# A change to a kernel

A Trainium2 kernel in raw Bass. Each change is traced through the code before it is run; then its result is given, and at the end why.

## The inputs

From the reference program:

~~~python
kernel_name = 'mk_xattn_ffn_d1_seqx_r4_23e59d'
~~~

The reference program's inputs, by name, type and shape:

~~~text
x: float32 [8, 256, 256]
ctx_768: float32 [8, 256, 192]
L0_xattn_Wq: float32 [256, 256]
L0_xattn_Wk: float32 [256, 192]
L0_xattn_Wv: float32 [256, 192]
L0_xattn_Wo: float32 [256, 256]
L0_xattn_bo: float32 [256]
L0_ffn_gw: float32 [256, 32]
L0_ffn_gb: float32 [32]
L0_ffn_w1: float32 [32, 256, 128]
L0_ffn_b1: float32 [32, 128]
L0_ffn_w3: float32 [32, 256, 128]
L0_ffn_b3: float32 [32, 128]
L0_ffn_w2: float32 [32, 128, 256]
L0_ffn_b2: float32 [32, 256]
L0_ffn_sw1: float32 [256, 256]
L0_ffn_sb1: float32 [256]
L0_ffn_sw3: float32 [256, 256]
L0_ffn_sb3: float32 [256]
L0_ffn_sw2: float32 [256, 256]
L0_ffn_sb2: float32 [256]
~~~

## The kernel

This version passes the check below. Parts that the changes do not touch are left out, as marked.

~~~python
from contextlib import ExitStack
import concourse.bass as bass
from concourse import mybir
F32 = mybir.dt.float32
F32R = mybir.dt.float32r
BF16 = mybir.dt.bfloat16
I32 = mybir.dt.int32
U16 = mybir.dt.uint16
U32 = mybir.dt.uint32
ALU = mybir.AluOpType
ACT = mybir.ActivationFunctionType
X = mybir.AxisListType.X
P = 128
BATCHES, LQ, D = 8, 256, 256
DKV = 192
HEADS, HD = 4, 64
TOKENS = BATCHES * LQ
TPB = LQ // P
TILES = TOKENS // P
KD = D // P
KC = DKV // 2
EXPERTS, INTER, TOPK = 32, 128, 4
GROUPS, GSIZE, TOPG = 8, 4, 4
SHARED = 2 * INTER
KS = SHARED // P
EPS = 1e-5
REGION = P + TOKENS
DISPATCH_ROWS = EXPERTS * REGION
ROW = D + 2 * EXPERTS
UNROLL = 6
HALF_STEP = UNROLL // 2
SLOT_TILES = -(-((TOKENS * TOPK + EXPERTS * (P - 1)) // P) // UNROLL) * UNROLL
LAST = SLOT_TILES // UNROLL - 1
LEAST = -(-(TOKENS * TOPK // P) // UNROLL) - 2
OUT_ROWS = TOKENS
SHARES = TOPK * TOKENS
IDLE = HALF_STEP - 1
GROUPED = (4, 4, 4, 2, 1, 1)
HALVES = 2
HALF = TILES // HALVES
SIXTH = 10923
MARK = 9.0
ABSENT = -5.0
PAD = EXPERTS // 2
WHOLE = 3
STEP_COUNT = 25
BODIES = SLOT_TILES // UNROLL
WORD_MAX = 0x7FFF7FFF
RSQRT_MAGIC = 0x5F3759DF
class Steps:
    def __init__(self, eng, sem):
        self.eng, self.sem, self.base, self.n, self.at = eng, sem, 0, 0, {}
    def body(self, base):
        self.base, self.n, self.at = base, 0, {}
    def did(self, ins, name):
        ins.then_inc(self.sem, 1)
        self.n += 1
        self.at[name] = self.n
    def count(self, name):
        return self.base + self.at[name]
    def need(self, name):
        self.eng.wait_ge(self.sem, self.count(name))
    def need_apart(self, name, other):
        nth = self.count(name)
        if not isinstance(nth, int):
            nth = self.eng.snap(self.eng.to_reg(nth), min_val=1)
        self.eng.wait_ge(other, 1)
        self.eng.wait_ge(self.sem, nth)
def spread(ap, axis, n):
    ap = ap.unsqueeze(axis)
    shape = list(ap.shape)
    shape[axis] = n
    return ap.to_broadcast(shape)
def product3(pe, y, stationary, moving, start, stop):
    for n, (w, x) in enumerate(((0, 0), (0, 1), (1, 0))):
        ins = pe.matmul(y, stationary[w], moving[x], start=start and n == 0, stop=stop and n == 2)
    return ins
def run_slots(eng, steps, slot, begin=lambda i, final=0: None):
    more, whole = steps
    assert LEAST * UNROLL >= 8
    begin(0)
    for u in range(-2, UNROLL):
        slot(0, u)
    with eng.Fori(1, LAST) as i:
        with eng.If(i < more + LEAST):
            begin(i)
            for u in range(UNROLL):
                slot(i, u)
    begin(more, UNROLL)
    with eng.If(whole < more):
        for u in range(HALF_STEP + 3):
            slot(more, u, HALF_STEP)
    with eng.Else():
        for u in range(UNROLL + 3):
            slot(more, u, UNROLL)
def values(eng, regs, row, last):
    eng.load(regs, row)
    return [eng.snap(r, min_val=0, max_val=last) for r in regs]
def steps_of(eng, steps):
    return [eng.value_load(steps[0:1, n:n + 1], min_val=0, max_val=LAST - LEAST) for n in range(2)]
class TileExperts:
    def __init__(self, eng, words, name, ahead=False):
        self.eng, self.words, self.ahead = eng, words, ahead
        self.at = {n: eng.alloc_register(f"{name}{n + 1}") for n in range(-1, 1 + ahead)}
        self.held = {}
    def move(self, to, of):
        self.eng.reg_mov(self.at[to], self.at[of])
        self.held[to] = self.eng.snap(self.at[to], min_val=0, max_val=WORD_MAX)
    def load(self, to, row):
        self.held[to], = values(self.eng, [self.at[to]], self.words[0:1, bass.ds(row, 1)], WORD_MAX)
    def begin(self, i, final=0):
        row, first = i + LEAST if final else i, isinstance(i, int) and i == 0
# ... lines 113 to 120 left out
    def of(self, u, d):
        n = u + d
        return (self.held[n // UNROLL] >> (16 * (n % UNROLL // 3) + 5 * (n % 3))) & (EXPERTS - 1)
def lies(i, u, d, final):
    return not (isinstance(i, int) and i * UNROLL + u + d < 0) and not (final and u + d >= final)
def ring(i, u, d, final):
    past = LEAST if final else 0
    return i * UNROLL + (past * UNROLL + u + d), (u + d) % UNROLL, i + (past + (u + d) // UNROLL)
def build(nc, a, out):
    with ExitStack() as ctx:
        def sb(name, shape, dt=F32):
            return ctx.enter_context(nc.sbuf_tensor(name, shape, dt))
        places = {}
        def slab(name, size):
            room = sb(name, [P, size])
            places[name] = nc.sbuf_base - 4 * size
            return room
        def within(name, shape, place, first):
            return nc.alloc_sbuf_tensor_at(name, [P, *shape], F32R, offset=places[place] + 4 * first)
        def sem(name):
            return ctx.enter_context(nc.semaphore(name))
        dispatch = nc.dram_tensor("dispatch", [DISPATCH_ROWS + IDLE * P, ROW], F32, kind="Internal").ap()
        shares = nc.dram_tensor("shares", [SHARES + (EXPERTS + IDLE) * P, D], F32, kind="Internal").ap()
        W13 = KD * 2 * INTER
        EC = EXPERTS // BATCHES
        WALL = W13 + D
# ... lines 147 to 163 left out
        PARTS = (0, 32, 64)
        ident = sb("ident", [P, P])
# ... lines 166 to 172 left out
        earlier = sb("earlier", [P, P], BF16)
        ones = sb("ones", [P, P], BF16)
        iota_e = sb("iota_e", [P, EXPERTS])
        region0 = sb("region0", [P, EXPERTS])
# ... lines 177 to 215 left out
        E_X_CHUNKS = -(-UNROLL * ROW // (KD * LQ))
# ... lines 217 to 259 left out
        FILL = 4
        gsum2 = sb("gsum2", [P, TPB, GROUPS + FILL])
        gtop = sb("gtop", [P, TPB, FILL + 8])
        gkept = sb("gkept", [P, TPB, GROUPS + FILL])
        masked = sb("masked", [P, TPB, EXPERTS + FILL])
        top = sb("top", [P, TPB, FILL + 8])
        marked = sb("marked", [P, TPB, EXPERTS + FILL])
        picked = slab("picked", TPB * EXPERTS * 4)
        chosen = sb("chosen", [P, TPB, EXPERTS], BF16)
        base = sb("base", [P, EXPERTS])
        rowof = sb("rowof", [P, TPB, EXPERTS])
        rows_own = sb("rows_own", [P, TPB, EXPERTS])
        rowtop = sb("rowtop", [P, TPB, 8])
        chosenT = sb("chosenT", [EXPERTS, TPB, P], BF16)
        slot_now = sb("slot_now", [P, 2, TPB * TOPK], U32)
        cnt = nc.alloc_sbuf_tensor_at("cnt", [P, 3, PAD + EXPERTS], F32, offset=places["bo"])
        cnti = nc.alloc_sbuf_tensor_at("cnti", [P, EXPERTS], I32, offset=places["bo"] + 4 * 3 * (PAD + EXPERTS))
        cols = nc.alloc_sbuf_tensor_at("cols", [P, 4], F32, offset=places["bo"] + 4 * (3 * PAD + 4 * EXPERTS))
        table = nc.alloc_sbuf_tensor_at("table", [1, 2, P], I32, offset=places["picked"])
        packed = nc.alloc_sbuf_tensor_at("packed", [1, 2 * BODIES + 2], U16, offset=places["picked"])
        begun = nc.alloc_sbuf_tensor_at("begun", [1, 2 * (LAST - LEAST)], F32, offset=places["bo"] + 4 * (3 * PAD + 4 * EXPERTS) + 32)
        begun_sums = sb("begun_sums", [1, 2])
        steps = sb("steps", [1, 2], I32)
        share_tiles = nc.alloc_sbuf_tensor_at("share_tiles", [1, TOPK - 1, UNROLL], F32, offset=places["bo"] + 4 * (3 * PAD + 4 * EXPERTS) + 96)
        sixths = nc.alloc_sbuf_tensor_at("sixths", [1, TOPK - 1, UNROLL], I32, offset=places["bo"] + 4 * (3 * PAD + 4 * EXPERTS) + 192)
        share_landed = nc.alloc_sbuf_tensor_at("share_landed", [1, (TOPK - 1) * UNROLL], I32, offset=places["picked"] + 256)
        packing = sb("packing", [P, 2 * BODIES + 2])
        e_number = nc.alloc_sbuf_tensor_at("e_number", [P, UNROLL], U32, offset=places["work"] + 4 * (2048 + 8))
        psS = ctx.enter_context(nc.psum_tensor("psS", [P, 4, 512], F32))
        psF = ctx.enter_context(nc.psum_tensor("psF", [P, 3, 512], F32))
        psG = ctx.enter_context(nc.psum_tensor("psG", [P, 512], F32))
        names = """x0_in x1_in x2_in xr_in wk_in wv_in wq_in wo_in gate_in bias_in shared_in w_in
            consts v_steps p_steps padding_ready
            norm1 xn_ready xnT_psum xnT_ready q_psum k_psum v_psum q_ready k_ready v_ready
            scores_psum nmax_ready probs_ready prcp_ready wide_ready turned_psum turned_ready pT_psum pT_ready attT_psum
            attT_ready proj_psum bias_split x1_ready xn2_ready xn2T_psum xn2T_ready xn2T_kept
            gate_psum gate_max gate_exp chosen_ready chosenT_psum chosenT_ready rank_psum rank_taken slots_ready
            cw_kept steps_ready table_cols table_psum table_ready padding_in
            sh_psum sh_silu sh_ready cw_copied cwT_psum cwT_ready sh_out_psum sh_added
            wkv_rounded wkv_split ctx_rounded ctx_split
            weights_rounded weights_split chunk_rounded chunk_split hs_split
            ew_ready exT_psum exT_ready eh_psum eg_ready em_ready ey_psum
            meta_copied shares_landed y_summed out_done""".split()
        s = {n: sem(n) for n in names}
        scattered = sem("scattered")
        ctx_in = [sem(f"ctx_in{i}") for i in range(2)]
        stats_ready = [sem(f"stats_ready{j}") for j in range(TPB)]
        rows_in = [sem(f"rows_in{r}") for r in range(UNROLL)]
        ey_ready = [sem(f"ey_ready{r}") for r in range(UNROLL)]
        added = [sem(f"added{r}") for r in range(UNROLL)]
        plane_in = [[sem(f"plane_in{k}_{h}") for h in range(HALVES)] for k in range(TOPK - 1)]
        shares_in = [sem(f"shares_in{g}") for g in range(len(GROUPED))]
        CONSTS = 14
        def wait_apart(eng, semaphore, value):
            eng.wait_ge(s["consts"], 1)
            eng.wait_ge(semaphore, value)
        def shared_bank(c, m):
            if c == 0:
                return psS[:, 0, :] if m else psF[:, 0, :]
            return psS[:, 2 * (c % 2) + m, :]
        def hidden_bank(u):
            return psF[:, 0, 0:2 * P] if u % 3 == 2 else psS[:, 2 + u % 3, 0:2 * P]
        def y_bank(u):
            return psG[:, 0:D] if u % 3 == 0 else psF[:, u % 3, 0:D]
        def proj_bank(b, j):
            last = isinstance(b, int) and b == BATCHES - 1
            return psF[:, 1 if j else 2 if last else 0, 0:D]
        def shares_bank(b):
            last = isinstance(b, int) and b == BATCHES - 1
            return psF[:, 2 if last else 0, :]
        block = ctx.enter_context(nc.Block())
        ds = bass.ds
        MID = (2, BATCHES - 2)
        @block.sync
        def _(sp):
            xv = a["x"].rearrange("(t p) d -> p t d", p=P)
            def context(b, par):
                sp.dma_start(ctx_now[0:KC, par], a["ctxT"][:, :, ds(b * LQ, LQ)]).then_inc(ctx_in[par], 16)
            sp.dma_start(x[:, 0:TPB, :], xv[:, 0:TPB, :]).then_inc(s["x0_in"], 16)
            sp.dma_start(wq, a["wq"]).then_inc(s["wq_in"], 16)
            sp.dma_start(x[:, TPB:2 * TPB, :], xv[:, TPB:2 * TPB, :]).then_inc(s["x1_in"], 16)
            context(1, 1)
            sp.wait_ge(s["wv_in"], 16)
            sp.dma_start(x[:, 2 * TPB:3 * TPB, :], xv[:, 2 * TPB:3 * TPB, :]).then_inc(s["x2_in"], 16)
            sp.dma_start(x[:, 3 * TPB:, :], xv[:, 3 * TPB:, :]).then_inc(s["xr_in"], 16)
            sp.dma_start(bo[:, :], a["bo"].partition_broadcast(P)).then_inc(s["bias_in"], 16)
# ... lines 346 to 353 left out
            def expert_weights(b):
                sp.dma_start(w[:, ds(b * EC, EC), :], a["w"][:, ds(b * EC, EC), :]).then_inc(s["w_in"], 16)
            fronts = dispatch[0:DISPATCH_ROWS].rearrange("(e r) d -> r e d", e=EXPERTS)[0:P]
            def expert_padding(b):
                sp.dma_start(fronts[:, ds(b * EC, EC), :], spread(padding[:, :], 1, EC)).then_inc(s["padding_in"], 16)
            sp.wait_ge(s["padding_ready"], 3)
            idle = dispatch[DISPATCH_ROWS:, :].rearrange("(i p) d -> p i d", p=P)
            sp.dma_start(idle[:, :, 0:D + EXPERTS], spread(padding[:, 0:D + EXPERTS], 1, IDLE)).then_inc(s["padding_in"], 16)
            sp.dma_start(idle[:, :, D + EXPERTS:ROW], idle_index[:, :, :]).then_inc(s["padding_in"], 16)
            expert_padding(0)
            expert_padding(1)
# ... lines 365 to 372 left out
            LATER = EXPERTS - 2
            sp.dma_start(w[:, EXPERTS - 2 * EC:LATER, :], a["w"][:, EXPERTS - 2 * EC:LATER, :]).then_inc(s["w_in"], 16)
            row_regs = [sp.alloc_register(f"row{r}") for r in range(UNROLL)]
            def load(i, past=0, first=0, last=UNROLL - 1):
                rows = values(sp, row_regs[first:last + 1], table[0:1, 1, ds(i * UNROLL + (past * UNROLL + first), last + 1 - first)], DISPATCH_ROWS + (IDLE - 1) * P)
                for r in range(first, last + 1):
                    if not isinstance(i, int):
                        sp.wait_ge(s["meta_copied"], i * UNROLL + (past * UNROLL + r - UNROLL + 1))
                    sp.dma_start(e_x[:, r, :], dispatch[ds(rows[r - first], P), :]).then_inc(rows_in[r], 16)
            sp.wait_ge(s["sh_added"], WHOLE)
            sp.wait_ge(s["weights_split"], 2)
            sp.dma_start(w[:, LATER:, :], a["w"][:, LATER:, :]).then_inc(s["w_in"], 16)
            sp.wait_ge(s["padding_in"], 16 * (BATCHES + 2))
            sp.wait_ge(scattered, 16 * TPB * TOPK * BATCHES)
            sp.wait_ge(s["chunk_split"], E_X_CHUNKS - WHOLE)
            sp.wait_ge(s["table_ready"], 1)
            load(0)
            sp.wait_ge(s["steps_ready"], 1)
            more, whole = steps_of(sp, steps)
            with sp.Fori(1, LAST) as i:
# ... lines 393 to 398 left out
            ov = out.rearrange("(t p) d -> p t d", p=P)
            sp.wait_ge(s["steps_ready"], 2)
            for k in range(TOPK - 1):
                counts = [sp.value_load(share_landed[0:1, n:n + 1], min_val=1, max_val=16 * BODIES) for n in range(k * UNROLL, (k + 1) * UNROLL)]
# ... lines 403 to 408 left out
            for g, n in enumerate(GROUPED):
                sp.dma_start(y_all[:, TOPK - 1, t:t + n, :], sv[TOPK - 1][:, t:t + n, :]).then_inc(shares_in[g], 16)
                t += n
            t = 0
# ... lines 413 to 418 left out
        def _(pool):
# ... lines 420 to 445 left out
            def count(dst, pattern, base, step):
                return pool.iota(dst, pattern=pattern, base=base, channel_multiplier=step, allow_small_or_imprecise_dtypes=True)
            count(iota_e[:, :], [[1, EXPERTS]], 0, 0).then_inc(s["consts"], 1)
            count(region0[:, :], [[REGION, EXPERTS]], P, 0).then_inc(s["consts"], 1)
            count(iota_p[:, :], [[0, 1]], 0, 1).then_inc(s["consts"], 1)
            st.did(count(token[:, 0:1], [[0, 1]], 0, TILES), "token")
# ... lines 452 to 458 left out
            def rest(low, whole, high, done):
                pool.tensor_tensor(low, whole, high.bitcast(F32), ALU.subtract).then_inc(s[done], 1)
            pool.wait_ge(s["wkv_rounded"], 1)
            rest(wk_low[0:KC], wk[0:KC], wk_high[0:KC], "wkv_split")
# ... lines 463 to 485 left out
            def split_chunk(c):
                pool.wait_ge(s["chunk_rounded"], c - WHOLE + 1)
                rest(xn2_low[c % 3][:, :, :], xn2T_all[:, c], xn2_high[c % 3][:, :, :], "chunk_split")
            def scatter(b, par, paced):
                wait_apart(pool, s["slots_ready"], b + 1)
                if b >= 1:
                    pool.wait_ge(scattered, 16 * TPB * TOPK * b)
                for n in range(TPB * TOPK):
                    if n in paced:
                        event, nth = paced[n]
                        wait_apart(pool, s[event], nth)
                    pool.indirect_dma_start(
                        dispatch, bass.IndirectOffsetOnAxis(ap=slot_now[:, par, n:n + 1], axis=0), xn2[:, par, n // TOPK, :], None).then_inc(scattered, 16)
                pool.tensor_copy(cw[:, TPB * b:TPB * b + TPB, 0:EXPERTS], xn2[:, par, :, D:D + EXPERTS]).then_inc(s["cw_kept"], 1)
            def in_step(b):
                if b == BATCHES - 1:
# ... lines 502 to 528 left out
            def nth_of(i, past=0):
                n = i + (past + 1)
                return n if isinstance(i, int) else pool.snap(pool.to_reg(n), min_val=1)
            def combine(u, nth, i=None, past=0):
                if i is not None:
                    ahead = i * UNROLL + (past * UNROLL + u + 2)
                    wait_apart(pool, s["ey_psum"], ahead if isinstance(i, int) else pool.snap(pool.to_reg(ahead), min_val=1))
                wait_apart(pool, ey_ready[u], nth)
                pool.indirect_dma_start(shares, bass.IndirectOffsetOnAxis(ap=e_number[:, u:u + 1], axis=0), e_y[:, u, :],
                                        None).then_inc(added[u], 16)
            def all_added(tiles):
                for r in range(UNROLL):
                    pool.wait_ge(added[r], more * 16 + 16 * (LEAST + (1 if r < tiles else 0)))
            for u in range(UNROLL):
                combine(u, nth_of(0), 0)
            pool.wait_ge(s["steps_ready"], 1)
            more, whole = steps_of(pool, steps)
            with pool.Fori(1, LAST) as i:
# ... lines 547 to 563 left out
        def _(act):
# ... lines 565 to 571 left out
            def norm_out(b):
                act.wait_ge(s["xnT_psum"], b + 1)
                act.activation(xnT, psF[:, 2, :].rearrange("p (k n) -> p k n", k=KD), ACT.Copy).then_inc(s["xnT_ready"], 1)
            def q_out(b):
                act.wait_ge(s["q_psum"], b + 1)
                act.activation(qT, psF[:, 2, :].rearrange("p (k n) -> p k n", k=KD), ACT.Copy,
                               scale=float(HD) ** -0.5).then_inc(s["q_ready"], 1)
            def k_out(b):
                act.wait_ge(s["k_psum"], b + 1)
                act.activation(kT, psF[:, 1, :].rearrange("p (k n) -> p k n", k=KD), ACT.Copy).then_inc(s["k_ready"], 1)
            def v_out(b, par):
                act.wait_ge(s["v_psum"], b + 1)
                act.activation(v_sb[:, par], psF[:, 0, :].rearrange("p (k n) -> p k n", k=2), ACT.Copy).then_inc(s["v_ready"], 1)
            def exps(b, j):
                act.wait_ge(s["nmax_ready"], TPB * b + (j + 1))
                for hp in range(HEADS):
                    ins = act.activation(probs[:, j, hp, :], psS[:, 2 * j + hp // 2, (hp % 2) * LQ:(hp % 2 + 1) * LQ], ACT.Exp,
                                         bias=nmax[:, j, hp:hp + 1], accum_out=psums[:, j, hp:hp + 1])
                ins.then_inc(s["probs_ready"], 1)
            def gate_exps(b):
                act.wait_ge(s["gate_max"], b + 1)
                for j in range(TPB):
                    ins = act.activation(gexp[:, j, :], logit[:, j, :], ACT.Exp, bias=gmax[:, j:j + 1], accum_out=gsum[:, j:j + 1])
                ins.then_inc(s["gate_exp"], 1)
            def probs_out(b, j):
                act.wait_ge(s["pT_psum"], TPB * b + (j + 1))
                act.activation(pT[:, j], psS[:, 2 * j:2 * j + 2, :].rearrange("p t (h q) -> p t h q", h=HEADS), ACT.Copy).then_inc(s["pT_ready"], 1)
            def turned_out(b):
                act.wait_ge(s["turned_psum"], b + 1)
                act.activation(turned, shares_bank(b).rearrange("p (k q) -> p k q", k=KD), ACT.Copy).then_inc(s["turned_ready"], 1)
            def round_context(b, par, nth):
                act.wait_ge(ctx_in[par], 16 * nth)
                act.activation(ctx_high[0:KC, par], ctx_now[0:KC, par], ACT.Copy).then_inc(s["ctx_rounded"], 1)
# ... lines 605 to 647 left out
            def chosen_out(b):
                act.wait_ge(s["chosenT_psum"], b + 1)
                if not isinstance(b, int) or b >= 1:
                    act.wait_ge(s["rank_psum"], b)
                with nc.allow_low_precision("zeros and ones"):
                    act.activation(chosenT[:, :, :], psF[0:EXPERTS, 2, 0:LQ].rearrange("p (t q) -> p t q", t=TPB), ACT.Copy).then_inc(s["chosenT_ready"], 1)
            def norm2_out(b):
                act.wait_ge(s["xn2T_psum"], b + 1)
                act.activation(xn2T, psG[:, :].rearrange("p (k n) -> p k n", k=KD), ACT.Copy).then_inc(s["xn2T_ready"], 1)
            def norm2_keep(b):
                act.wait_ge(s["xn2T_ready"], b + 1)
                act.activation(xn2T_all[:, ds(b, 1), :, :].rearrange("p a k n -> p (a k) n"), xn2T, ACT.Copy).then_inc(s["xn2T_kept"], 1)
            def round_chunk(c):
                act.wait_ge(s["xn2T_kept"], c + 1)
# ... lines 662 to 665 left out
            def weights_now(c):
                act.wait_ge(s["cw_kept"], c + 1)
                if c >= 1:
                    act.wait_ge(s["cwT_psum"], c)
                act.activation(cw_now[:, :, :], cw[:, TPB * c:TPB * c + TPB, :], ACT.Copy).then_inc(s["cw_copied"], 1)
            def weights_out(c):
                act.wait_ge(s["cwT_psum"], c + 1)
                if c >= 1:
                    act.wait_ge(s["sh_out_psum"], c)
                act.activation(cwT[:, :, :], psF[0:EXPERTS + 1, 2, 0:LQ].rearrange("p (t q) -> p t q", t=TPB), ACT.Copy).then_inc(s["cwT_ready"], 1)
            def silu(c, m):
                act.wait_ge(s["sh_psum"], KS * c + (m + 1))
                act.activation(hs[:, c % 2, m, :], shared_bank(c, m)[:, 0:LQ], ACT.Silu, bias=sb13[:, m:m + 1]).then_inc(s["sh_silu"], 1)
# ... lines 679 to 700 left out
            for c in range(BATCHES):
# ... lines 702 to 721 left out
                if c == 5:
                    act.wait_ge(s["table_psum"], 1)
                    act.activation(table[0:1, 1, :], psG[0:1, 0:P], ACT.Copy).then_inc(s["table_ready"], 1)
                    act.activation(packed[0:1, :], psG[0:1, P:P + 2 * BODIES + 2], ACT.Copy).then_inc(s["table_ready"], 1)
            tile_experts = TileExperts(act, packed[0:1, :].bitcast(I32), "act_word")
            def experts(i, u, final=0):
                if lies(i, u, 2, final):
                    t, _, _ = ring(i, u, 2, final)
                    act.wait_ge(s["exT_psum"], t + 1)
                    act.activation(e_xT[:, (u + 2) % 3], psS[:, u % 2, 0:D].rearrange("p (k q) -> p k q", k=KD), ACT.Copy).then_inc(s["exT_ready"], 1)
                if lies(i, u, -1, final):
                    t, r, n = ring(i, u, -1, final)
                    if not isinstance(n, int) or n >= 1:
                        act.wait_ge(added[r], n * 16)
                    own = ds(tile_experts.of(u, -1), 1)
                    act.activation(e_meta[:, r:r + 1], e_weight[:, r, own], ACT.Copy)
                    act.activation(e_number[:, r:r + 1], e_index[:, r, own], ACT.Copy).then_inc(s["meta_copied"], 1)
                if lies(i, u, 0, final):
                    t, _, _ = ring(i, u, 0, final)
                    act.wait_ge(s["eh_psum"], t + 1)
                    act.activation(e_g[:, u % 3, :], hidden_bank(u)[:, 0:P], ACT.Silu,
                                   bias=b13[:, 0, ds(tile_experts.of(u, 0), 1)]).then_inc(s["eg_ready"], 1)
            act.wait_ge(s["table_ready"], 2)
            act.wait_ge(s["w_in"], 16 * (BATCHES + 1))
            act.wait_ge(s["steps_ready"], 1)
            run_slots(act, steps_of(act, steps), experts, tile_experts.begin)
        @block.tensor
        def _(pe):
# ... lines 750 to 762 left out
            def context(b, par):
                return (ctx_high[0:KC, par], ctx_low[0:KC, par]), not (isinstance(b, int) and b == 0)
# ... lines 765 to 862 left out
            def ranks(b):
                pe.wait_ge(s["chosen_ready"], b + 1)
                pe.wait_ge(s["q_ready"], min(b + 4, BATCHES) if isinstance(b, int) else b + 4)
                pe.matmul(psG[:, 0:32], earlier[:, :], chosen[:, 0, :], start=True, stop=True)
                pe.matmul(psG[:, 32:64], earlier[:, :], chosen[:, 1, :], start=True, stop=False)
# ... lines 868 to 873 left out
            def rank_index(b):
                index = psG[:, 128:128 + TPB * EXPERTS]
                pe.matmul(index, same[:, :], token_parts[:, 0:1].to_broadcast([P, TPB * EXPERTS]), start=True, stop=False)
                pe.matmul(index, same[:, :], spread(token_parts[:, ds(TPB * b + 1, TPB)], 2, EXPERTS), start=False, stop=False)
                pe.wait_ge(s["chosenT_ready"], b + 1)
                for j in range(TPB):
                    ins = pe.matmul(index[:, j * EXPERTS:(j + 1) * EXPERTS], chosenT[:, j, :], planes_of[:, :], start=False, stop=j == TPB - 1)
                ins.then_inc(s["rank_psum"], 1)
# ... lines 882 to 982 left out
            step(BATCHES - 1, 1, False, False, True, True)
            last = BATCHES - 1
            for c in range(BATCHES):
                shared_down(c, c % 2)
                if c == 3:
                    ranks(last)
                if c == 1:
                    norm2_T(last, 1)
                    pe.wait_ge(s["weights_split"], 2)
                if c + 2 < BATCHES:
                    shared_up(c + 2, 0)
                    if c == 1:
                        gate(last)
                    shared_up(c + 2, 1)
                if c == 0:
                    ranks(last - 1)
                    rank_index(last - 1)
                if c == 3:
                    rank_index(last)
                if c == 5:
                    pe.wait_ge(s["table_cols"], 2)
                    pe.matmul(psG[0:1, P:P + 2 * BODIES + 2], cols[:, 0:1], packing[:, :], start=True, stop=True)
                    pe.matmul(psG[0:1, 0:P], cols[:, 1:2], ident[:, :], start=True, stop=True).then_inc(s["table_psum"], 1)
            tile_experts = TileExperts(pe, packed[0:1, :].bitcast(I32), "pe_word")
            def experts(i, u, final=0):
                if lies(i, u, 0, final):
                    pe.wait_ge(s["exT_ready"], ring(i, u, 0, final)[0] + 1)
                if lies(i, u, 2, final):
                    t, r, n = ring(i, u, 2, final)
                    pe.wait_ge(rows_in[r], 16 * (n + 1))
                    for k in range(KD):
                        ins = pe.transpose(psS[:, u % 2, k * P:(k + 1) * P], e_x[:, r, k * P:(k + 1) * P], ident[:, :])
                    ins.then_inc(s["exT_psum"], 1)
                if lies(i, u, 0, final):
                    t, _, _ = ring(i, u, 0, final)
                    pe.wait_ge(s["ew_ready"], t + 1)
                    if isinstance(i, int) and i == 0 and u == 2:
                        pe.wait_ge(s["sh_added"], BATCHES)
                    if lies(i, u, -3, final):
                        pe.wait_ge(s["em_ready"], t - 2)
                    for m in range(2):
                        for k in range(KD):
                            ins = pe.matmul(hidden_bank(u)[:, m * P:(m + 1) * P], e_w13k[:, u % UNROLL, k, m * INTER:(m + 1) * INTER],
                                            e_xT[:, u % 3, k, :], start=(k == 0), stop=(k == KD - 1))
                    ins.then_inc(s["eh_psum"], 1)
                if lies(i, u, -2, final):
                    t, _, _ = ring(i, u, -2, final)
                    pe.wait_ge(s["em_ready"], t + 1)
                    if lies(i, u, -5, final):
                        _, r, n = ring(i, u, -5, final)
                        pe.wait_ge(ey_ready[r], n + 1)
                    pe.matmul(y_bank(u + 1), e_mT[:, (u + 1) % 3, :],
                              w[:, ds(tile_experts.of(u, -2), 1), W13:].rearrange("p a n -> p (a n)"), start=True, stop=True).then_inc(s["ey_psum"], 1)
            pe.wait_ge(s["sh_ready"], KS * BATCHES)
            pe.wait_ge(s["table_ready"], 2)
            pe.wait_ge(s["w_in"], 16 * (BATCHES + 1))
            pe.wait_ge(s["steps_ready"], 1)
            run_slots(pe, steps_of(pe, steps), experts, tile_experts.begin)
        @block.vector
        def _(dve):
            st = Steps(dve, s["v_steps"])
            def rounded(high, whole):
                return dve.tensor_copy(high, whole)
            def round_context(b, par, nth):
                dve.wait_ge(ctx_in[par], 16 * nth)
                rounded(ctx_high[0:KC, par], ctx_now[0:KC, par]).then_inc(s["ctx_rounded"], 1)
            def rest_of_context(b, par):
                dve.wait_ge(s["ctx_rounded"], b)
                dve.tensor_tensor(ctx_low[0:KC, par], ctx_now[0:KC, par], ctx_high[0:KC, par].bitcast(F32), ALU.subtract).then_inc(s["ctx_split"], 1)
            def rsqrt_var(n, var):
                st.did(dve.tensor_scalar(rsq[:, 0, 0:n], var, EPS, None, ALU.add), "var")
            def rsqrt_half(n):
                st.need("var")
                st.did(dve.tensor_scalar(rsq[:, 1, 0:n].bitcast(I32), rsq[:, 0, 0:n].bitcast(I32), 1, None, ALU.arith_shift_right), "half")
            def rsqrt_guess(n):
                st.need("half")
                y = rsq[:, 1, 0:n].bitcast(I32)
                st.did(dve.tensor_scalar(y, y, -1.0, float(RSQRT_MAGIC), ALU.mult, ALU.add), "root")
            def newton_wy(n, tmp):
                st.need("root")
                st.did(dve.tensor_tensor(tmp, rsq[:, 0, 0:n], rsq[:, 1, 0:n], ALU.mult), "wy")
            def newton_wyy(n, tmp):
                st.need("wy")
                st.did(dve.scalar_tensor_tensor(tmp, tmp, -0.5, rsq[:, 1, 0:n], ALU.mult, ALU.mult), "wyy")
            def newton_root(n, tmp, to=None):
                st.need("wyy")
                y = rsq[:, 1, 0:n]
                st.did(dve.scalar_tensor_tensor(y if to is None else to, tmp, 1.5, y, ALU.add, ALU.mult), "root")
            def maxima(b, j):
                dve.wait_ge(s["scores_psum"], TPB * b + (j + 1))
                dve.tensor_reduce(nmax[:, j, :], psS[:, 2 * j:2 * j + 2, :].rearrange("p a (c n) -> p a c n", c=2), X, ALU.max,
                                  negate=True).then_inc(s["nmax_ready"], 1)
            def share(b):
                dve.wait_ge(s["probs_ready"], TPB * (b + 1))
                dve.reciprocal(prcp[:, :, :], psums[:, :, :]).then_inc(s["prcp_ready"], 1)
            def divide(b):
                dve.wait_ge(s["turned_ready"], b + 1)
                dve.wait_ge(s["attT_psum"], b + 1)
                dve.tensor_tensor(attT, psF[:, 1, :].rearrange("p (k q) -> p k q", k=KD), turned,
                                  ALU.mult).then_inc(s["attT_ready"], 1)
            for loaded, t0, t1 in (("x0_in", 0, TPB), ("x1_in", TPB, 2 * TPB), ("x2_in", 2 * TPB, 3 * TPB), ("xr_in", 3 * TPB, TILES)):
                dve.wait_ge(s[loaded], 16)
# ... lines 1085 to 1100 left out
                st.need("root")
                dve.scalar_tensor_tensor(nmr1[:, t0:t1], mv1[:, t0:t1, 0], -1.0, rstd1[:, t0:t1], ALU.mult, ALU.mult).then_inc(s["norm1"], 1)
                if loaded == "x1_in":
                    for given, high, whole in (("wk_in", wk_high, wk), ("wv_in", wv_high, wv)):
# ... lines 1105 to 1110 left out
            dve.wait_ge(s["gate_in"], 32)
            dve.tensor_copy(base[:, :], region0[:, :]).then_inc(s["rank_taken"], 1)
            def by_group(z):
                return z[:, :, :].rearrange("p t (g c) -> p (t g) c", c=GSIZE)
            def gate_logits(b):
                dve.wait_ge(s["gate_psum"], b + 1)
                st.did(dve.tensor_tensor(logit[:, :, :], psG[:, 0:TPB * EXPERTS].rearrange("p (t e) -> p t e", t=TPB),
                                         spread(gb[:, :], 1, TPB), ALU.add), "logit")
            def gate_maxima():
                st.need("logit")
                dve.tensor_reduce(gmax[:, :], logit[:, :, :], X, ALU.max, negate=True).then_inc(s["gate_max"], 1)
            def route_pairs(b):
                dve.wait_ge(s["gate_exp"], b + 1)
# ... lines 1124 to 1128 left out
            def route_groups():
                st.need("pairs")
                st.did(dve.tensor_reduce(gsum2[:, :, 0:GROUPS], pairs[:, :, :].rearrange("p (t g) c -> p t g c", t=TPB), X, ALU.max), "groups")
            def route_top_groups():
                st.need_apart("groups", s["consts"])
                for j in range(TPB):
                    ins = dve.max(gtop[:, j, FILL:], gsum2[:, j, :])
                st.did(ins, "group order")
            def route_keep():
                st.need_apart("group order", s["consts"])
                for j in range(TPB):
                    ins = dve.match_replace(gkept[:, j, :], gtop[:, j, 0:8], gsum2[:, j, :], MARK)
                st.did(ins, "groups kept")
# ... lines 1142 to 1147 left out
            def route_best():
                st.need_apart("masked", s["consts"])
                for j in range(TPB):
                    ins = dve.max(top[:, j, FILL:], masked[:, j, :])
                st.did(ins, "best")
            def route_mark():
                st.need_apart("best", s["consts"])
                for j in range(TPB):
                    ins = dve.match_replace(marked[:, j, :], top[:, j, 0:8], masked[:, j, :], MARK)
                st.did(ins, "marked")
            def route_chosen():
                st.need("marked")
                with nc.allow_low_precision("zeros and ones"):
                    ins = dve.tensor_scalar(chosen[:, :, :], marked[:, :, 0:EXPERTS], MARK, None, ALU.is_ge)
                ins.then_inc(s["chosen_ready"], 1)
            def route_weights(b, par):
                dve.wait_ge(s["chosen_ready"], b + 1)
                for j in range(TPB):
                    dve.scalar_tensor_tensor(xn2[:, par, j, D:D + EXPERTS], masked[:, j, 0:EXPERTS], grcp[:, j:j + 1], chosen[:, j, :], ALU.mult, ALU.mult)
            def rank_rows(b):
                dve.wait_ge(s["rank_psum"], b + 1)
                dve.wait_ge(s["rank_taken"], b + 1)
                st.did(dve.tensor_tensor(rowof[:, :, :], psG[:, 0:TPB * EXPERTS].rearrange("p (t e) -> p t e", t=TPB),
                                         spread(base[:, :], 1, TPB), ALU.add), "rowof")
            def rank_base(par):
                st.need("rowof")
                st.did(dve.tensor_tensor(rows_own[:, :, :], rowof[:, :, :], chosen[:, :, :], ALU.mult), "rows own")
                st.did(dve.tensor_tensor(base[:, :], psG[:, 64:64 + EXPERTS], base[:, :], ALU.add), "base")
                dve.tensor_copy(xn2[:, par, :, D + EXPERTS:ROW],
                                psG[:, 128:128 + TPB * EXPERTS].rearrange("p (t e) -> p t e", t=TPB)).then_inc(s["rank_taken"], 1)
            def rank_top():
                st.need_apart("rows own", s["consts"])
                for j in range(TPB):
                    ins = dve.max(rowtop[:, j, :], rows_own[:, j, :])
                st.did(ins, "row order")
            def rank_out(par):
                st.need("row order")
                dve.tensor_copy(slot_now[:, par, :].rearrange("p (t k) -> p t k", t=TPB), rowtop[:, :, 0:TOPK]).then_inc(s["slots_ready"], 1)
            def rows_of(b, j):
                return x[:, ds(TPB * b + j, 1), :].rearrange("p a d -> p (a d)")
            def residual(b, j):
                dve.wait_ge(s["proj_psum"], TPB * b + (j + 1))
                dve.tensor_tensor(rows_of(b, j), proj_bank(b, j), rows_of(b, j), ALU.add).then_inc(s["x1_ready"], 1)
            def norm2(b, par, tail, attended=True):
                n, tmp = TPB, rstd2[:, :]
                nth = b + 1 if isinstance(b, int) else dve.snap(dve.to_reg(b + 1), min_val=1)
                for j in range(TPB):
                    residual(b, j)
                    wait_apart(dve, s["x1_ready"], TPB * b + (j + 1))
                    dve.bn_stats(st2[:, j, :], rows_of(b, j)).then_inc(stats_ready[j], 1)
                if tail:
# ... lines 1199 to 1214 left out
                if attended:
                    share(b + 1)
                rsqrt_half(n)
                rsqrt_guess(n)
# ... lines 1219 to 1222 left out
                if not attended:
                    shared_hidden(1)
                if tail:
                    rank_rows(b - 1)
                newton_wy(n, tmp)
                if tail:
                    rank_base(1 - par)
                newton_wyy(n, tmp)
                if tail:
                    rank_top()
                newton_root(n, tmp, rstd2[:, :])
                if tail:
                    rank_out(1 - par)
                st.need("root")
                if not isinstance(b, int) or b >= 2:
                    dve.wait_ge(scattered, 16 * TPB * TOPK * (b - 1))
                    dve.wait_ge(s["cw_kept"], b - 1)
                for j in range(TPB):
                    dve.tensor_scalar(xn2[:, par, j, 0:D], rows_of(b, j), mv2[:, j, 0:1], rstd2[:, j:j + 1], ALU.subtract,
                                      ALU.mult).then_inc(s["xn2_ready"], 1)
            def shared_hidden(c):
                for m in range(KS):
                    dve.wait_ge(s["sh_silu"], KS * c + (m + 1))
                    dve.scalar_tensor_tensor(hs[:, c % 2, m, :], shared_bank(c, m)[:, LQ:2 * LQ], sb13[:, KS + m:KS + m + 1], hs[:, c % 2, m, :],
                                             ALU.add, ALU.mult).then_inc(s["sh_ready"], 1)
            def split_hidden(c):
                dve.wait_ge(s["sh_ready"], KS * (c + 1))
                st.did(rounded(hs_high[c % 2][:, :, :], hs[:, c % 2]), "high")
                st.need("high")
                dve.tensor_tensor(hs_low[c % 2][:, :, :], hs[:, c % 2], hs_high[c % 2][:, :, :].bitcast(F32), ALU.subtract).then_inc(s["hs_split"], 1)
            def shared_add(c):
                dve.wait_ge(s["sh_out_psum"], c + 1)
                xt = x[:, TPB * c:TPB * c + TPB, :]
                dve.tensor_tensor(xt, psF[:, c % 2, :].rearrange("p (t d) -> p t d", t=TPB), xt, ALU.add).then_inc(s["sh_added"], 1)
            def step(b, par, front, front2, tail, tail2):
                if tail:
# ... lines 1259 to 1285 left out
            last = BATCHES - 1
            norm2(last, 1, True, attended=False)
            shared_add(0)
            shared_hidden(2)
            shared_add(1)
            gate_logits(last)
            gate_maxima()
            route_pairs(last)
            route_groups()
            shared_hidden(3)
            split_hidden(3)
            route_top_groups()
            route_keep()
            route_mask()
            route_best()
            route_mark()
            route_chosen()
            route_weights(last, 1)
            shared_add(2)
            shared_hidden(4)
            split_hidden(4)
            rank_rows(last)
            rank_base(1)
            rank_top()
            rank_out(1)
            shared_add(3)
            shared_hidden(5)
            split_hidden(5)
            dve.wait_ge(s["rank_taken"], BATCHES + 1)
            st.did(dve.memset(cnt[:, :, :], 0.0), "cnt0")
            st.did(dve.scalar_tensor_tensor(cnti[:, :], base[:, :], float(P - 1), region0[:, :], ALU.add, ALU.subtract), "tokens")
            st.need("tokens")
            st.did(dve.tensor_scalar(cnti[:, :], cnti[:, :], P.bit_length() - 1, None, ALU.arith_shift_right), "tiles")
            st.need("tiles")
            st.need("cnt0")
            st.did(dve.tensor_copy(cnt[:, 0, PAD:], cnti[:, :]), "prefix0")
            k, cur, n = 1, 0, 0
            while k < EXPERTS:
                st.need(f"prefix{n}")
                n += 1
                st.did(dve.tensor_tensor(cnt[:, 1 - cur, PAD:], cnt[:, cur, PAD:], cnt[:, cur, PAD - k:PAD + EXPERTS - k], ALU.add), f"prefix{n}")
                k, cur = 2 * k, 1 - cur
            ends, other, expert, idle_row = cnt[:, cur, PAD:], cnt[:, 1 - cur, PAD:], cols[:, 2:3], cols[:, 3:4]
            tile0 = cnt[:, 2, PAD:]
            st.need(f"prefix{n}")
            st.did(dve.tensor_scalar(begun[:, :], iota_e[0:1, 2 * (LEAST + 1):2 * (LAST + 1)], float(HALF_STEP), ends[0:1, EXPERTS - 1:EXPERTS], ALU.mult, ALU.is_lt), "begun")
            st.did(dve.tensor_scalar(other, ends, iota_p[:, 0:1], None, ALU.is_le), "before")
            st.need("begun")
            st.did(dve.tensor_reduce(begun_sums[:, :], begun[:, :].rearrange("p (i h) -> p h i", h=2), X, ALU.add), "begun sums")
            st.did(dve.scalar_tensor_tensor(tile0, ends, -float(P), base[:, :], ALU.mult, ALU.add), "tile0")
            st.did(dve.tensor_scalar(idle_row, ends[:, EXPERTS - 1:EXPERTS], -float(P), float(DISPATCH_ROWS), ALU.mult, ALU.add), "idle row")
            st.need("before")
            st.did(dve.tensor_reduce(expert, other, X, ALU.add), "expert")
            st.did(dve.tensor_tensor(share_tiles[:, :, :], spread(ends[0:1, EXPERTS - TOPK:EXPERTS - 1], 2, UNROLL), spread(iota_e[0:1, 0:UNROLL], 1, TOPK - 1), ALU.subtract), "share tiles")
            st.need("begun sums")
            dve.tensor_copy(steps[:, :], begun_sums[:, :]).then_inc(s["steps_ready"], 1)
            st.need("share tiles")
            st.did(dve.tensor_scalar(sixths[:, :, :], share_tiles[:, :, :], float(UNROLL - 1), float(SIXTH), ALU.add, ALU.mult), "sixths")
            st.need("sixths")
            dve.tensor_scalar(share_landed[:, :].rearrange("p (k r) -> p k r", k=TOPK - 1), sixths[:, :, :], 16, 4, ALU.arith_shift_right, ALU.logical_shift_left).then_inc(s["steps_ready"], 1)
            st.need("expert")
            st.did(dve.tensor_scalar(other, iota_e[:, :], expert, None, ALU.is_equal), "own")
            st.need("idle row")
            st.did(dve.tensor_scalar(cnt[:, 1 - cur, PAD - 1:PAD], expert, EXPERTS - 0.5, idle_row, ALU.is_gt, ALU.mult), "idle")
            dve.tensor_scalar(cols[:, 0:1], expert, EXPERTS - 1.0, None, ALU.min).then_inc(s["table_cols"], 1)
            st.need("own")
            st.did(dve.tensor_tensor(other, other, tile0, ALU.mult), "tile0 of own")
            st.need("tile0 of own")
            st.need("idle")
            st.did(dve.tensor_reduce(cnt[:, 2, 0:1], cnt[:, 1 - cur, PAD - 1:], X, ALU.add), "begin")
            st.need("begin")
            dve.scalar_tensor_tensor(cols[:, 1:2], iota_p[:, 0:1], float(P), cnt[:, 2, 0:1], ALU.mult, ALU.add).then_inc(s["table_cols"], 1)
            for c in range(4, BATCHES - 2):
                shared_add(c)
                if c + 2 < BATCHES:
                    shared_hidden(c + 2)
                    split_hidden(c + 2)
            tile_experts = TileExperts(dve, packed[0:1, :].bitcast(I32), "dve_word", True)
            def experts(i, u, final=0):
                if isinstance(i, int) and i == 0 and u == 0:
                    shared_add(BATCHES - 2)
                    shared_add(BATCHES - 1)
                if lies(i, u, -1, final):
                    t, _, _ = ring(i, u, -1, final)
                    dve.wait_ge(s["eg_ready"], t + 1)
                    if lies(i, u, -4, final):
                        dve.wait_ge(s["ey_psum"], t - 2)
                    dve.scalar_tensor_tensor(e_mT[:, (u + 2) % 3, :], hidden_bank(u + 2)[:, P:2 * P], b13[:, 1, ds(tile_experts.of(u, -1), 1)],
                                             e_g[:, (u + 2) % 3, :], ALU.add, ALU.mult).then_inc(s["em_ready"], 1)
                if lies(i, u, 2, final):
                    dve.tensor_copy(e_w13[:, (u + 2) % UNROLL, :], w[:, ds(tile_experts.of(u, 2), 1), 0:W13].rearrange("p a n -> p (a n)")).then_inc(s["ew_ready"], 1)
                if lies(i, u, -3, final):
                    t, r, n = ring(i, u, -3, final)
                    dve.wait_ge(s["ey_psum"], t + 1)
                    dve.wait_ge(s["meta_copied"], t + 1)
                    dve.tensor_scalar(e_y[:, r, :], y_bank(u), e_meta[:, r:r + 1], None,
                                      ALU.mult).then_inc(ey_ready[r], 1)
            dve.wait_ge(s["table_ready"], 2)
            dve.wait_ge(s["w_in"], 16 * (BATCHES + 1))
            dve.wait_ge(s["steps_ready"], 1)
            run_slots(dve, steps_of(dve, steps), experts, tile_experts.begin)
            for k in range(TOPK - 1):
# ... lines 1388 to 1395 left out
            for g, n in enumerate(GROUPED):
                xt = x[:, t:t + n, :]
                dve.wait_ge(shares_in[g], 16)
                dve.tensor_tensor(xt, y_all[:, TOPK - 1, t:t + n, :], xt, ALU.add).then_inc(s["y_summed"], 1)
                t += n
_OUT = (BATCHES, LQ, D)
def _halves(w):
    return w.reshape(2, w.shape[0] // 2, -1).transpose(1, 0, 2)
def kernel(**inputs):
# ... lines 1405 to 1427 left out
    aps = {n: nc.dram_tensor(f"in_{n}", v.shape, mb.dt.from_np(v.dtype), kind="ExternalInput").ap() for n, v in laid.items()}
    out = nc.dram_tensor("out", [OUT_ROWS, D], F32, kind="ExternalOutput").ap()
# ... lines 1430 to 1433 left out
~~~

## The check

Each version is built for the chip and then run in the instruction-level simulator with its race detector on. The run must end, and the outputs must be finite and agree with the reference within bounds. A version can fail by a data race, a semaphore race, a deadlock, NaN or inf, wrong values, a read of memory that it has not written, or a refusal by the build. The simulator fills memory that was never written with NaN and refuses most reads of bytes that still belong to an earlier tile.

## Change 1, to the kernel above

~~~diff
--- before.py
+++ after.py
@@ -270,6 +270,12 @@
         rowof = sb("rowof", [P, TPB, EXPERTS])
         rows_own = sb("rows_own", [P, TPB, EXPERTS])
         rowtop = sb("rowtop", [P, TPB, 8])
+        EARLY = 2
+        lowest = sb("lowest", [P, BATCHES, TPB, EARLY])
+        latest = sb("latest", [P, EARLY])
+        latest_row = sb("latest_row", [1, EARLY])
+        ended = sb("ended", [1, EARLY, EXPERTS])
+        early_tiles = sb("early_tiles", [1, EARLY])
         chosenT = sb("chosenT", [EXPERTS, TPB, P], BF16)
         slot_now = sb("slot_now", [P, 2, TPB * TOPK], U32)
         cnt = nc.alloc_sbuf_tensor_at("cnt", [P, 3, PAD + EXPERTS], F32, offset=places["bo"])
@@ -294,7 +300,7 @@
             scores_psum nmax_ready probs_ready prcp_ready wide_ready turned_psum turned_ready pT_psum pT_ready attT_psum
             attT_ready proj_psum bias_split x1_ready xn2_ready xn2T_psum xn2T_ready xn2T_kept
             gate_psum gate_max gate_exp chosen_ready chosenT_psum chosenT_ready rank_psum rank_taken slots_ready
-            cw_kept steps_ready table_cols table_psum table_ready padding_in
+            cw_kept steps_ready table_cols table_psum latest_rows table_ready padding_in
             sh_psum sh_silu sh_ready cw_copied cwT_psum cwT_ready sh_out_psum sh_added
             wkv_rounded wkv_split ctx_rounded ctx_split
             weights_rounded weights_split chunk_rounded chunk_split hs_split
@@ -330,6 +336,7 @@
         block = ctx.enter_context(nc.Block())
         ds = bass.ds
         MID = (2, BATCHES - 2)
+        LATEST0 = P + 2 * BODIES + 2
         @block.sync
         def _(sp):
             xv = a["x"].rearrange("(t p) d -> p t d", p=P)
@@ -1001,6 +1008,9 @@
                     rank_index(last)
                 if c == 5:
                     pe.wait_ge(s["table_cols"], 2)
+                    pe.wait_ge(s["latest_rows"], 1)
+                    for k in range(EARLY):
+                        pe.matmul(psG[0:1, LATEST0 + k * P:LATEST0 + (k + 1) * P], latest[:, k:k + 1], ident[:, :], start=True, stop=True)
                     pe.matmul(psG[0:1, P:P + 2 * BODIES + 2], cols[:, 0:1], packing[:, :], start=True, stop=True)
                     pe.matmul(psG[0:1, 0:P], cols[:, 1:2], ident[:, :], start=True, stop=True).then_inc(s["table_psum"], 1)
             tile_experts = TileExperts(pe, packed[0:1, :].bitcast(I32), "pe_word")
@@ -1036,7 +1046,7 @@
             pe.wait_ge(s["sh_ready"], KS * BATCHES)
             pe.wait_ge(s["table_ready"], 2)
             pe.wait_ge(s["w_in"], 16 * (BATCHES + 1))
-            pe.wait_ge(s["steps_ready"], 1)
+            pe.wait_ge(s["steps_ready"], 2)
             run_slots(pe, steps_of(pe, steps), experts, tile_experts.begin)
         @block.vector
         def _(dve):
@@ -1180,9 +1190,13 @@
                 for j in range(TPB):
                     ins = dve.max(rowtop[:, j, :], rows_own[:, j, :])
                 st.did(ins, "row order")
-            def rank_out(par):
+            def rank_out(b, par):
                 st.need("row order")
                 dve.tensor_copy(slot_now[:, par, :].rearrange("p (t k) -> p t k", t=TPB), rowtop[:, :, 0:TOPK]).then_inc(s["slots_ready"], 1)
+                own = lowest[:, ds(b, 1), :, :].rearrange("p a t k -> p (a t) k")
+                ins = dve.tensor_copy(own, rowtop[:, :, TOPK - EARLY:TOPK])
+                if isinstance(b, int) and b == BATCHES - 1:
+                    st.did(ins, "lowest")
             def rows_of(b, j):
                 return x[:, ds(TPB * b + j, 1), :].rearrange("p a d -> p (a d)")
             def residual(b, j):
@@ -1232,7 +1246,7 @@
                     rank_top()
                 newton_root(n, tmp, rstd2[:, :])
                 if tail:
-                    rank_out(1 - par)
+                    rank_out(b - 1, 1 - par)
                 st.need("root")
                 if not isinstance(b, int) or b >= 2:
                     dve.wait_ge(scattered, 16 * TPB * TOPK * (b - 1))
@@ -1307,11 +1321,13 @@
             rank_rows(last)
             rank_base(1)
             rank_top()
-            rank_out(1)
+            rank_out(last, 1)
             shared_add(3)
             shared_hidden(5)
             split_hidden(5)
             dve.wait_ge(s["rank_taken"], BATCHES + 1)
+            st.need("lowest")
+            dve.tensor_reduce(latest[:, :], lowest[:, :, :, :].rearrange("p b t k -> p k (b t)"), X, ALU.max).then_inc(s["latest_rows"], 1)
             st.did(dve.memset(cnt[:, :, :], 0.0), "cnt0")
             st.did(dve.scalar_tensor_tensor(cnti[:, :], base[:, :], float(P - 1), region0[:, :], ALU.add, ALU.subtract), "tokens")
             st.need("tokens")
@@ -1336,13 +1352,8 @@
             st.did(dve.tensor_scalar(idle_row, ends[:, EXPERTS - 1:EXPERTS], -float(P), float(DISPATCH_ROWS), ALU.mult, ALU.add), "idle row")
             st.need("before")
             st.did(dve.tensor_reduce(expert, other, X, ALU.add), "expert")
-            st.did(dve.tensor_tensor(share_tiles[:, :, :], spread(ends[0:1, EXPERTS - TOPK:EXPERTS - 1], 2, UNROLL), spread(iota_e[0:1, 0:UNROLL], 1, TOPK - 1), ALU.subtract), "share tiles")
             st.need("begun sums")
             dve.tensor_copy(steps[:, :], begun_sums[:, :]).then_inc(s["steps_ready"], 1)
-            st.need("share tiles")
-            st.did(dve.tensor_scalar(sixths[:, :, :], share_tiles[:, :, :], float(UNROLL - 1), float(SIXTH), ALU.add, ALU.mult), "sixths")
-            st.need("sixths")
-            dve.tensor_scalar(share_landed[:, :].rearrange("p (k r) -> p k r", k=TOPK - 1), sixths[:, :, :], 16, 4, ALU.arith_shift_right, ALU.logical_shift_left).then_inc(s["steps_ready"], 1)
             st.need("expert")
             st.did(dve.tensor_scalar(other, iota_e[:, :], expert, None, ALU.is_equal), "own")
             st.need("idle row")
@@ -1360,6 +1371,24 @@
                 if c + 2 < BATCHES:
                     shared_hidden(c + 2)
                     split_hidden(c + 2)
+            dve.wait_ge(s["table_ready"], 2)
+            st.did(dve.tensor_reduce(latest_row[:, :], psG[0:1, LATEST0:LATEST0 + EARLY * P].rearrange("p (k t) -> p k t", k=EARLY), X, ALU.max), "latest row")
+            st.need("latest row")
+            for k in range(EARLY):
+                own = EARLY - 1 - k
+                ins = dve.scalar_tensor_tensor(ended[0:1, k, :], region0[0:1, :], latest_row[0:1, own:own + 1], ends[0:1, :], ALU.is_le, ALU.mult)
+            st.did(ins, "ended")
+            st.need("ended")
+            st.did(dve.tensor_reduce(early_tiles[:, :], ended[:, :, :], X, ALU.max), "early tiles")
+            st.need("early tiles")
+            dve.tensor_tensor(share_tiles[0:1, EARLY:, :], spread(ends[0:1, EXPERTS - TOPK + EARLY:EXPERTS - 1], 2, UNROLL),
+                              spread(iota_e[0:1, 0:UNROLL], 1, TOPK - 1 - EARLY), ALU.subtract)
+            st.did(dve.tensor_tensor(share_tiles[0:1, 0:EARLY, :], spread(early_tiles[0:1, :], 2, UNROLL), spread(iota_e[0:1, 0:UNROLL], 1, EARLY),
+                                     ALU.subtract), "share tiles")
+            st.need("share tiles")
+            st.did(dve.tensor_scalar(sixths[:, :, :], share_tiles[:, :, :], float(UNROLL - 1), float(SIXTH), ALU.add, ALU.mult), "sixths")
+            st.need("sixths")
+            dve.tensor_scalar(share_landed[:, :].rearrange("p (k r) -> p k r", k=TOPK - 1), sixths[:, :, :], 16, 4, ALU.arith_shift_right, ALU.logical_shift_left).then_inc(s["steps_ready"], 1)
             tile_experts = TileExperts(dve, packed[0:1, :].bitcast(I32), "dve_word", True)
             def experts(i, u, final=0):
                 if isinstance(i, int) and i == 0 and u == 0:
~~~

### Trace

1. Hunks in order.
- New SBUF `lowest` [128,8,2,2], `latest` [128,2], `latest_row` [1,2], `ended` [1,2,32], `early_tiles` [1,2].
- New semaphore `latest_rows`.
- `LATEST0 = P + 2 * BODIES + 2`.
- PE, `c == 5`: waits on `latest_rows`; two matmuls into `psG[0:1, LATEST0...]`.
- PE's `steps_ready` wait goes from 1 to 2.
- `rank_out(b, par)` also copies `rowtop[:, :, 2:4]` into `lowest[:, b]`; `did("lowest")` for integer b = 7.
- `norm2` passes `b - 1`; the last call passes `last`.
- DVE reduces `lowest` into `latest`, incrementing `latest_rows`.
- The `share_tiles`/`sixths`/`share_landed` block leaves its place.
- It returns after the `shared_add(4..5)` loop, behind `table_ready` 2, fed by a DVE read of `psG`, `ended` and `early_tiles`.

2. Constants. SLOT_TILES: (8192 + 4064)//128 = 95, rounded up to 96. BODIES = 16, LAST = 15, LEAST = 11 − 2 = 9, REGION = 2176. LATEST0 = 128 + 34 = 162. The matmuls write columns 162..289 and 290..417, below 512 and apart from `packing` (128..161) and the table (0..127).

3. Do four `start=True` matmuls in one bank harm each other? The Trainium skill, "PSUM — Partial Sum Buffer", states that a first-flag matmul clears bits over the bank but leaves the data. Each of the four overwrites its own columns and none accumulates, so all four results stay readable. Operands: `latest[:, k:k+1]` is fp32 [128,1] stationary, `ident` fp32 [128,128] moving, output fp32 on one partition.

4. Earlier users of those columns. `rank_index(last)` wrote 128..191, read by the last copy of `rank_base`, which increments `rank_taken`. DVE passes `wait_ge(s["rank_taken"], BATCHES + 1)` before it produces `latest_rows` and `table_cols`, and PE waits on both. That closes the overwrite.

5. DVE's new read of `psG`. `dve.wait_ge(s["table_ready"], 2)` follows both ACT copies, which follow `table_psum`, attached to the last matmul. The Trainium skill, "TensorE: Matmul & The Clock Gate", states that matmuls end in program order, so the two new ones are complete. ACT's reads of the bank are finished, so no ACT/DVE collision. The next PE write is `y_bank(u + 1)` with (u+1)%3 = 0, at u = 2; PE now sits behind `steps_ready` 2, incremented by the `share_landed` write, downstream of "latest row" through `need` at each link. The read precedes that matmul.

6. `steps_ready`. Increments: the `steps` copy, then `share_landed`, both on DVE. ACT, Pool and SP wait for 1 to read `steps`; SP and PE wait for 2. The first increment is long complete before the second: `table_cols`, `table_psum` and `table_ready` lie between. DVE's own wait for 1 is passed at value 1 or 2, the same two increments as before.

7. Deadlock? DVE now waits for `table_ready` 2 before the second `steps_ready`. PE reaches `c == 5` needing `table_cols` 2 and `latest_rows` 1, both issued by DVE earlier. ACT copies the table in its `c == 5` pass. DVE already had the same wait just after this point with only register setup between, so nothing new stands before it. PE's final wait depends on DVE steps that need only `table_ready`. No cycle forms.

8. `lowest`: who writes it? `norm2(b, tail)` writes row b − 1, the final call row 7. `norm2(last, ...)` gives row 6. The calls in `step` are left out; every batch needs `rank_out` for `slots_ready` to reach b + 1, so rows 0..7 are each written once. In the loop `ds(b - 1, 1)` is a register offset along the free dimension of an SBUF output, fp32, 16-byte steps.

9. Step count. `did("lowest")` fires only with integer b = 7; `rank_out(b - 1)` from `norm2(last)` has 6. The loop body count stays at STEP_COUNT, and `need("lowest")` finds its name after the loop. The earlier copies carry no increment. Is the reduce ordered behind them? The PSUM skill page states that VectorE's queue is strict FIFO; the reduce waits for the semaphore of the latest writer, and many semaphored DVE steps separate the older ones. The read-after-write is covered by `st.need("lowest")`.

10. `rowtop` write-after-read. The new copy reads `rowtop` with no increment for b < 7; the next writer is `rank_top`'s `max` one batch later. The following DVE instructions, `tensor_scalar(xn2...)` with `xn2_ready`, complete after it in the queue. Next batch's `rank_top` waits on "rows own", a later DVE increment that implies earlier DVE work finished. The read side is behind `st.need("row order")`.

11. The unsemaphored `tensor_tensor(share_tiles[0:1, 2:, :])` is directly followed by the one carrying "share tiles"; they write disjoint bytes (48..71 and 0..47), and `sixths` waits on the second. It reads `ends[30:31]` spread to [1,1,6]. Both SBUF inputs start at partition 0. The two `ended` writes go to different rows with the increment on the last; in0, pointer scalar and in1 all start at partition 0.

12. Aliases. `share_landed` sits at `picked` + 256, 72 bytes. `table[0,1,:]` occupies 512..1023, `packed` 0..67. No overlap with what ACT writes; the slab is 1024 bytes. `share_tiles` (96..167) and `sixths` (192..263) past the `cols` offset keep their places, clear of `begun` (32..79). `ends` lives in `cnt`: five prefix rounds leave cur = 1; later writes touch `cnt[:,0]` and `cnt[:,2]` only, so `ends` is intact when read later.

13. Values. `max` returns descending, so `rowtop[..., 3]` is the token's lowest row and `[..., 2]` the next. `own = 1 - k`: k = 0 uses the lowest, k = 1 the second lowest. Rows of expert e start at region0[e] = 2176e + 128 and stay below region0[e+1]. `region0 <= latest_row` selects experts up to the largest one used for that plane; the maximum of the nondecreasing `ends` gives its end tile. The old bounds were `ends[28]`, `ends[29]`, `ends[30]` for k = 0,1,2: the largest possible expert for the lowest, second and third choice. The new bound is the actual one, in the same orientation. The lines that build `planes_of` and SP's waits on `added` are left out.

14. Range. `value_load(min_val=1)`: count = ((tiles − r + 5)·10923 >> 16) << 4. With tiles = 40, r = 5: 40·10923 >> 16 = 6, giving 96. It is nonzero when tiles ≥ 6; the maximum over 2048 tokens of the lowest expert covers all 2048 lowest shares, so at least 16 tiles. Rows are below 69632, exact in fp32; a small matmul error cannot cross unless the row equals region0[e] exactly, and the same identity matmul carries table rows in `cols[:, 1:2]`, a product with 1.0 plus zeros.

15. One remaining question: SP now reads plane k of `shares` while later tiles still scatter into `shares`. Those tiles write other planes or padding rows, by index; the old bound already let tiles of experts 29..31 overlap plane 0, and waits on `added[r]` at an intermediate count existed. ACT's `wait_ge(added[r], n * 16)` keeps one DMA per semaphore in flight, so each count is met by a fixed increment.

16. Weighing. No printed line shows a certain fault. The riskiest new access is DVE's read of `psG` columns 162..417, closed by `table_ready` 2 before and PE's `steps_ready` 2 after. Next is the unsemaphored `lowest` copy, closed by `st.need("lowest")`. SBUF grows by roughly half a KiB; the total cannot be formed. The version is expected to pass.

Verdict before the run: it passes the check (chance of passing: 66 in 100).

### Result

The version passed the check. It also gave the right result on a Trainium2 chip.

## Why change 1 passed

A near version failed with a data race:

~~~text
PsumBankConflict: PSUM bank conflict (core 0): Activation READ(psG) and the earlier PE WRITE(psG) both use PSUM bank 7, partitions 0-31, and nothing orders them: the earlier instruction is PE instruction #948 and engine Activation is only synchronized with PE instructions through #946.
Prior Instruction I-3419 :  PE Matmult out=[dt.float32@psG_set+290:[[512, 1], [1, 128]]] in=[dt.float32@ident_set:[[128, 128], [1, 128]], dt.float32@latest_set+1:[[2, 128], [1, 1]]] start_tensor_calc=True stop_tensor_calc=True tile_size=(128, 32) tile_position=(0, 0)  update:S[latest_psum]++1
[cut]
~~~

From that version to this one:

~~~diff
--- before.py
+++ after.py
@@ -301,5 +301,5 @@
             attT_ready proj_psum bias_split x1_ready xn2_ready xn2T_psum xn2T_ready xn2T_kept
             gate_psum gate_max gate_exp chosen_ready chosenT_psum chosenT_ready rank_psum rank_taken slots_ready
-            cw_kept steps_ready table_cols table_psum latest_rows latest_psum table_ready padding_in
+            cw_kept steps_ready table_cols table_psum latest_rows table_ready padding_in
             sh_psum sh_silu sh_ready cw_copied cwT_psum cwT_ready sh_out_psum sh_added
             wkv_rounded wkv_split ctx_rounded ctx_split
@@ -1009,10 +1009,9 @@
                 if c == 5:
                     pe.wait_ge(s["table_cols"], 2)
+                    pe.wait_ge(s["latest_rows"], 1)
+                    for k in range(EARLY):
+                        pe.matmul(psG[0:1, LATEST0 + k * P:LATEST0 + (k + 1) * P], latest[:, k:k + 1], ident[:, :], start=True, stop=True)
                     pe.matmul(psG[0:1, P:P + 2 * BODIES + 2], cols[:, 0:1], packing[:, :], start=True, stop=True)
                     pe.matmul(psG[0:1, 0:P], cols[:, 1:2], ident[:, :], start=True, stop=True).then_inc(s["table_psum"], 1)
-                    pe.wait_ge(s["latest_rows"], 1)
-                    for k in range(EARLY):
-                        ins = pe.matmul(psG[0:1, LATEST0 + k * P:LATEST0 + (k + 1) * P], latest[:, k:k + 1], ident[:, :], start=True, stop=True)
-                    ins.then_inc(s["latest_psum"], 1)
             tile_experts = TileExperts(pe, packed[0:1, :].bitcast(I32), "pe_word")
             def experts(i, u, final=0):
@@ -1374,5 +1373,4 @@
                     split_hidden(c + 2)
             dve.wait_ge(s["table_ready"], 2)
-            dve.wait_ge(s["latest_psum"], 1)
             st.did(dve.tensor_reduce(latest_row[:, :], psG[0:1, LATEST0:LATEST0 + EARLY * P].rearrange("p (k t) -> p k t", k=EARLY), X, ALU.max), "latest row")
             st.need("latest row")
~~~

The tightest place is the PSUM bank of `psG`. At `c == 5`, PE writes columns 162..417 for `latest`, while ScalarE reads columns 0..161 for `table` and `packed`. The Trainium skill, "PSUM — Partial Sum Buffer", gives the rule: two engines on one bank and quadrant collide even on disjoint columns.

ScalarE's guard there is `act.wait_ge(s["table_psum"], 1)`. In this version both `latest` matmuls stand before the matmul that carries `.then_inc(s["table_psum"], 1)`. Matmuls finish in program order, as step 5 cites, so that one increment covers all four writes.

The near version issued the `latest` matmuls after it. Its message names I-3419, the write at `psG_set+290` (162 + 128, so k = 1), as PE instruction #948, with Activation synchronized only through #946. Two matmuls back from k = 1 in the near version stands the `table_psum` matmul, which matches #946, and the printed ScalarE reads of `psG` behind that wait are the two table copies. The columns differ, but both accesses use bank 7, partitions 0-31. Message and skill page agree. The near version on a chip: not run.

VectorE's new read of the bank waits for `table_ready` 2, which follows both copies. PE's next write there, `y_bank(u + 1)` at u = 2, stands behind `pe.wait_ge(s["steps_ready"], 2)`.

The trace in hindsight. Step 5 decided it: `table_psum` sits on the last of the four matmuls, so every reader of `psG` behind it follows all four. Step 16 ranked VectorE's read riskiest; the near run failed on ScalarE's read against the new matmuls, which step 5 closed only in passing. Steps 8 and 9 rested on the left-out `step`; steps 13 and 15 on left-out lines (`planes_of`, SP's plane waits). Steps 9, 10 and 11 took queue order as completion order; step 14 assumed the identity matmul exact. The simulator pass settles these for the checker, and the SBUF space; the chip run shows right values for these inputs.

To carry over. When matmuls are added to a PSUM bank that another engine already reads, check each such read: either PE has waited for it before the new ones, or its own wait covers the new ones, for instance through an increment by a matmul at or after them. Disjoint columns in the same bank and quadrant give no protection.
